# Softmax shift row: one transpose per head into two shift rows, spread by a selector mask

A Trainium2 kernel in raw Bass, reviewed for correctness before it was run.

## The reference

~~~python
import numpy as np
import jax
import jax.numpy as jnp
def _softmax(x, axis=-1):
    return jax.nn.softmax(x, axis=axis)
def _gelu(x):
    return jax.nn.gelu(x, approximate=True)
def _silu(x):
    return jax.nn.silu(x)
def _sigmoid(x):
    return jax.nn.sigmoid(x)
def _layernorm(x, axis=-1, eps=1e-05):
    m = jnp.mean(x, axis=axis, keepdims=True)
    v = jnp.var(x, axis=axis, keepdims=True)
    return (x - m) / jnp.sqrt(v + eps)
def _scatter_add(tgt, idx, src, axis=0):
    return tgt.at[idx].add(src)
def _segment_sum(src, seg, n):
    return jax.ops.segment_sum(src, seg, n)
kernel_name = 'mk_flamingo_gated_d1_seqx_r8_480754'
def setup_inputs(seed: int=0):
    np.random.seed(seed)
    _w = jnp.asarray
    def _rec_inputs():
        import jax
        import jax.numpy as jnp
        _rk = jax.random.key(seed)
        x = 7.22e-05 + 1 * jax.random.normal(jax.random.fold_in(_rk, 1), (2, 256, 128), jnp.float32)
        _lenS = 256 - jax.random.randint(jax.random.fold_in(_rk, 7), (2,), 0, max(1, 256 // 4) + 1, jnp.int32)
        _lenS2 = 512 - jax.random.randint(jax.random.fold_in(_rk, 8), (2,), 0, max(1, 512 // 4) + 1, jnp.int32)
        _ctx_1024P = jax.random.normal(jax.random.fold_in(_rk, 11), (2, 16, 128), jnp.float32)
        _ctx_1024c = jax.random.dirichlet(jax.random.fold_in(_rk, 511), 0.3 * jnp.ones((16,), jnp.float32), (2, 512))
        _ctx_1024t = jnp.einsum('bsk,bkd->bsd', _ctx_1024c, _ctx_1024P)
        _ctx_1024t = _ctx_1024t * jax.lax.rsqrt(jnp.mean(jnp.square(_ctx_1024t)) + 1e-12) * 0.953939
        ctx_1024 = 4.13588e-05 + 0.999923 * (_ctx_1024t + 0.3 * jax.random.normal(jax.random.fold_in(_rk, 611), (2, 512, 128), jnp.float32))
        _g = jax.random.normal(jax.random.fold_in(_rk, 9001), (2, 1), jnp.float32)
        _g = jnp.sign(_g) * jnp.maximum(jnp.abs(_g), 1.0) + (_g == 0) * 1.0
        g_xattn = _g[0]
        g_ffn = _g[1]
        return (x, ctx_1024, g_xattn, g_ffn)
    x, ctx_1024, g_xattn, g_ffn = _rec_inputs()
    def _L0_xattn_setup():
        import jax, jax.numpy as jnp
        import numpy as np
        HEADS = 8
        DIM_HEAD = 64
        key = jax.random.key(seed)
        ks = jax.random.split(key, 9)
        B, N1, N2, D = (4, 256, 256, 128)
        inner = HEADS * DIM_HEAD
        s_in = 1.0 / np.sqrt(D)
        s_inner = 1.0 / np.sqrt(inner)
        return {'x1': jax.random.normal(ks[0], (B, N1, D), jnp.float32), 'x2': jax.random.normal(ks[1], (B, N2, D), jnp.float32), 'Wq1': jax.random.normal(ks[2], (D, inner), jnp.float32) * s_in, 'Wk1': jax.random.normal(ks[3], (D, inner), jnp.float32) * s_in, 'Wv1': jax.random.normal(ks[4], (D, inner), jnp.float32) * s_in, 'Wk2': jax.random.normal(ks[5], (D, inner), jnp.float32) * s_in, 'Wv2': jax.random.normal(ks[6], (D, inner), jnp.float32) * s_in, 'Wo': jax.random.normal(ks[7], (inner, D), jnp.float32) * s_inner, 'bo': jnp.zeros((D,), jnp.float32)}
    _L0_xattn_all = _L0_xattn_setup()
    _L0_xattn_in = {k: v for k, v in _L0_xattn_all.items() if k in ('Wq1', 'Wk1', 'Wv1', 'Wk2', 'Wv2', 'Wo', 'bo')}
    del _L0_xattn_all
    def _L0_ffn_setup():
        import jax, jax.numpy as jnp
        import numpy as np
        B, S, DIM = (4, 256, 128)
        E, K, HID = (8, 2, 512)
        key = jax.random.key(seed)
        ks = jax.random.split(key, 8)
        init = lambda k, sh: jax.random.normal(k, sh, jnp.float32) * 0.02
        return {'x': jax.random.normal(ks[0], (B, S, DIM), jnp.float32), 'gate_w': init(ks[1], (DIM, E)), 'gate_b': jnp.zeros((E,), jnp.float32), 'w1': init(ks[2], (E, DIM, HID)), 'b1': jnp.zeros((E, HID), jnp.float32), 'w2': init(ks[3], (E, HID, DIM)), 'b2': jnp.zeros((E, DIM), jnp.float32), 'ws1': init(ks[4], (DIM, HID)), 'bs1': jnp.zeros((HID,), jnp.float32), 'ws2': init(ks[5], (HID, DIM)), 'bs2': jnp.zeros((DIM,), jnp.float32)}
    _L0_ffn_all = _L0_ffn_setup()
    _L0_ffn_in = {k: v for k, v in _L0_ffn_all.items() if k in ('gate_w', 'gate_b', 'w1', 'b1', 'w2', 'b2', 'ws1', 'bs1', 'ws2', 'bs2')}
    del _L0_ffn_all
    return {'x': x, 'ctx_1024': ctx_1024, 'g_xattn': g_xattn, 'g_ffn': g_ffn, 'L0_xattn_Wq1': _L0_xattn_in['Wq1'], 'L0_xattn_Wk1': _L0_xattn_in['Wk1'], 'L0_xattn_Wv1': _L0_xattn_in['Wv1'], 'L0_xattn_Wk2': _L0_xattn_in['Wk2'], 'L0_xattn_Wv2': _L0_xattn_in['Wv2'], 'L0_xattn_Wo': _L0_xattn_in['Wo'], 'L0_xattn_bo': _L0_xattn_in['bo'], 'L0_ffn_gate_w': _L0_ffn_in['gate_w'], 'L0_ffn_gate_b': _L0_ffn_in['gate_b'], 'L0_ffn_w1': _L0_ffn_in['w1'], 'L0_ffn_b1': _L0_ffn_in['b1'], 'L0_ffn_w2': _L0_ffn_in['w2'], 'L0_ffn_b2': _L0_ffn_in['b2'], 'L0_ffn_ws1': _L0_ffn_in['ws1'], 'L0_ffn_bs1': _L0_ffn_in['bs1'], 'L0_ffn_ws2': _L0_ffn_in['ws2'], 'L0_ffn_bs2': _L0_ffn_in['bs2']}
def reference(x, ctx_1024, g_xattn, g_ffn, L0_xattn_Wq1, L0_xattn_Wk1, L0_xattn_Wv1, L0_xattn_Wk2, L0_xattn_Wv2, L0_xattn_Wo, L0_xattn_bo, L0_ffn_gate_w, L0_ffn_gate_b, L0_ffn_w1, L0_ffn_b1, L0_ffn_w2, L0_ffn_b2, L0_ffn_ws1, L0_ffn_bs1, L0_ffn_ws2, L0_ffn_bs2):
    import jax
    import jax.numpy as jnp
    def _L0_xattn_ref(x1, x2, Wq1, Wk1, Wv1, Wk2, Wv2, Wo, bo):
        import jax, jax.numpy as jnp
        import numpy as np
        HEADS = 8
        DIM_HEAD = 64
        h, d = (HEADS, DIM_HEAD)
        scale = d ** (-0.5)
        B, N1, _ = x1.shape
        N2 = x2.shape[1]
        def split_heads(t, n):
            return t.reshape(B, n, h, d)
        q1 = split_heads(x1 @ Wq1, N1)
        k1 = split_heads(x1 @ Wk1, N1)
        v1 = split_heads(x1 @ Wv1, N1)
        k2 = split_heads(x2 @ Wk2, N2)
        v2 = split_heads(x2 @ Wv2, N2)
        k = jnp.concatenate([k1, k2], axis=1)
        v = jnp.concatenate([v1, v2], axis=1)
        sim = jnp.einsum('bihd,bjhd->bhij', q1.astype(jnp.float32), k.astype(jnp.float32)) * scale
        attn = jax.nn.softmax(sim, axis=-1)
        out = jnp.einsum('bhij,bjhd->bihd', attn, v)
        out = out.reshape(B, N1, h * d)
        return out @ Wo + bo
    def _L0_ffn_ref(x, gate_w, gate_b, w1, b1, w2, b2, ws1, bs1, ws2, bs2):
        import jax, jax.numpy as jnp
        import numpy as np
        B, S, DIM = (4, 256, 128)
        E, K, HID = (8, 2, 512)
        orig_shape = x.shape
        xf = x.reshape(-1, DIM)
        logits = xf @ gate_w + gate_b
        top_w, top_i = jax.lax.top_k(logits, K)
        gw = jax.nn.softmax(top_w, axis=-1).astype(xf.dtype)
        combine = (gw[:, :, None] * jax.nn.one_hot(top_i, E, dtype=xf.dtype)).sum(axis=1)
        out = jnp.zeros_like(xf)
        for e in range(E):
            h = jax.nn.gelu(xf @ w1[e] + b1[e], approximate=False)
            out = out + combine[:, e:e + 1] * (h @ w2[e] + b2[e])
        shared = jax.nn.gelu(xf @ ws1 + bs1, approximate=False) @ ws2 + bs2
        return (out + shared).reshape(orig_shape)
    x = x + jnp.tanh(g_xattn[0]) * _L0_xattn_ref(_layernorm(x, axis=-1), ctx_1024, L0_xattn_Wq1, L0_xattn_Wk1, L0_xattn_Wv1, L0_xattn_Wk2, L0_xattn_Wv2, L0_xattn_Wo, L0_xattn_bo)
    x = x + jnp.tanh(g_ffn[0]) * _L0_ffn_ref(_layernorm(x, axis=-1), L0_ffn_gate_w, L0_ffn_gate_b, L0_ffn_w1, L0_ffn_b1, L0_ffn_w2, L0_ffn_b2, L0_ffn_ws1, L0_ffn_bs1, L0_ffn_ws2, L0_ffn_bs2)
    return x
_drawn_inputs = setup_inputs
def setup_inputs(seed=0):
    import zlib
    import numpy as np
    out = dict(_drawn_inputs(seed))
    spreads = {'L0_xattn_bo': (0.0, 0.1),
     'L0_ffn_gate_b': (0.0, 0.1),
     'L0_ffn_b1': (0.0, 0.534),
     'L0_ffn_b2': (0.0, 0.1),
     'L0_ffn_bs1': (0.0, 0.409),
     'L0_ffn_bs2': (0.0, 0.1)}
    factors = {}
    for name, (base, spread) in spreads.items():
        noise = np.random.default_rng([zlib.crc32(name.encode()), seed]).standard_normal(out[name].shape)
        drawn = base * np.exp(spread * noise) if base else spread * noise
        out[name] = jnp.asarray(drawn.astype(out[name].dtype))
    for name, factor in factors.items():
        out[name] = (out[name] * factor).astype(out[name].dtype)
    return out
~~~

## The kernel before

This version passed the check below.

Parts that the change does not touch are left out, as marked.

~~~python
from contextlib import ExitStack
from math import log
from struct import pack, unpack
import concourse.bass as bass
from concourse import mybir
F32 = mybir.dt.float32
F16 = mybir.dt.float16
ALU = mybir.AluOpType
ACT = mybir.ActivationFunctionType
AX_X = mybir.AxisListType.X
P = 128
B = 2
T1 = 256
T2 = 512
D = 128
HEADS = 8
DH = 64
INNER = HEADS * DH
PAIRS = HEADS // 2
KEYS = T1 + T2
KT = KEYS // P
QT = T1 // P
NT = B * QT
NH = B * HEADS
E = 8
NE = E + 1
HID = 512
HC = HID // P
NW = 6
WK2, WK1, WQ, WV2, WV1, WO = range(NW)
RING = 4
EORDER = [E] + list(range(E))
EPS = 1e-5
S_ACTV = 64.0
S_W = 1024.0
S_SCORE = S_ACTV * S_ACTV
SHIFT_ROW = S_SCORE
SHIFT_PAIR, = unpack("<f", pack("<ee", SHIFT_ROW, SHIFT_ROW))
P_SCALE = S_ACTV
SHIFT_P = log(P_SCALE) * DH ** 0.5
NONE = -3.0e38
PICKED = 3.0e38
ST_LAG = 2
HI_LAG = 3
PV_LAG = 4
FFN0 = NH + ST_LAG
NF = B * NE
STEPS = FFN0 + NF + 4
TAIL0 = [HEADS + PV_LAG, NH + PV_LAG + 1]
BIAS_STEP = 10
EARLY = 3
FSPLIT0 = 15
TAIL_O0, TAIL_O1, TAIL_WO, TAIL_X, TAIL_GATE, TAIL_COMB, TAIL_B2 = TAIL_STAGES = (0, 1, 2, 4, 5, 7, 8)
def late_items(i, q):
# ... lines 55 to 58 left out
    return range(n, n + counts[2 * i + q])
def place(h):
    return h % 2 * PAIRS + h // 2
def tail_of(i):
# ... lines 63 to 73 left out
LAST_V = 2
ITEMS = plan_items()
NI = len(ITEMS)
WARM_START, WARM_LAYERNORM, WARM_STEP = 14, 9, 8
LATE_PLAN = [(2, 2), (2, 1), (0, 1), (0, 1)]
LATE_SLOT = [1, 2, 3, 1, 2, 1, 2, 3, 3]
LATE = len(LATE_SLOT)
SLOT = [(n - (NI - LATE)) % 4 for n in range(NI - LATE)] + LATE_SLOT
def before(n, slot):
    return max([m + 1 for m in range(n) if SLOT[m] == slot], default=0)
SPLIT_BEFORE = {1: [WK2, WK1], 2: [WQ], 5: [WV2], 8: [WV1], 10: [WO]}
SPLIT_ORDER = [w for n in sorted(SPLIT_BEFORE) for w in SPLIT_BEFORE[n]]
BY_POOL = [WV2, WO]
SPLIT_AT = {w: sum(1 for v in SPLIT_ORDER[:SPLIT_ORDER.index(w) + 1] if v not in BY_POOL) for w in SPLIT_ORDER}
GROUPS = [[(0, 1), (1, PAIRS)], [(0, 2), (2, PAIRS)]]
def group_of(b, p):
    return max(p0 for p0, _ in GROUPS[b] if p0 <= p)
LO_LAST = NH - 1
# ... lines 92 to 95 left out
HB = 3
SHARED_LO = range(NF - 1, NF)
# ... lines 98 to 115 left out
MISC = plan_misc()
def block_kernel(nc, x, ctx_in, g_xattn, g_ffn, Wq1, Wk1, Wv1, Wk2, Wv2, Wo, bo,
                 gate_w, gate_b, w1, b1, w2, b2, ws1, bs1, ws2, bs2, out):
    stack = ExitStack()
    with stack:
        def sb(name, shape, dt):
            return stack.enter_context(nc.sbuf_tensor(name, shape, dt))
        def sem(name):
            return stack.enter_context(nc.semaphore(name))
        x_sb = sb("x_sb", [P, NT, D], F32)
        prob_all = sb("prob", [P, 2 * 2 * 3 * T1], F32)
        ctx_sb = prob_all[:, 0:B * T2 // P * D].rearrange("p (t d) -> p t d", d=D)
        prob_one = prob_all[:, 0:2 * 3 * T1].rearrange("p (a t n) -> p a t n", a=2, t=3)
        prob_two = prob_all[:, 2 * 3 * T1:].rearrange("p (a t n) -> p a t n", a=2, t=3)
        def prob(j, g):
            return (prob_one, prob_two)[g][:, j % 2]
        xT = sb("xT", [P, 2, B * T1], F16)
        cT = sb("cT", [P, 2, B * T2], F16)
        ring = sb("ring", [P, RING, 2, 512], F32)
        wa = sb("wa", [P, 2, NW, 512], F16)
        wf = sb("wf", [P, 2, NE, 2, 512], F16)
        kab = sb("kab", [P, 2, HEADS, KEYS], F16)
        k_a = kab[:, 0]
        k_b = kab[:, 1]
        kflat = kab[:, :, :, :].rearrange("p a h n -> p (a h n)")
        hid = kflat[:, 0:4096].bitcast(F32).rearrange("p (u n) -> p u n", u=2)
        hid_hi = kflat[:, 4096:7168].rearrange("p (u n) -> p u n", u=HB)
        hid_lo = kflat[:, 7168:10240].rearrange("p (u n) -> p u n", u=HB)
        k_nat = sb("k_nat", [P, 2, PAIRS, KEYS], F16)
        qab = sb("qab", [P, 2, HEADS, B * T1], F16)
        q_a = qab[:, 0]
        q_b = qab[:, 1]
        qo = sb("qo", [P, 2, 4, 512], F16)
        q_nat = qo
        oT = qo
        v_hi = sb("v_hi", [P, B * KT, HEADS, DH + 1], F16)
        v_lo = sb("v_lo", [P, B * KT, HEADS, DH], F16)
        p_hi = sb("p_hi", [P, 3, KT, T1], F16)
        p_lo = sb("p_lo", [P, 3, KT, T1], F16)
        o_sb = sb("o_sb", [P, NT, INNER], F32)
        xn = sb("xn", [P, NT, D], F32)
        acc = sb("acc", [P, NT, D], F32)
        x2T = sb("x2T", [P, NT * P], F32)
        x2h = sb("x2h", [P, 2, NT * P], F16)
        zeros = sb("zeros", [P, 256], F16)
        ident = sb("ident", [P, P], F32)
        b1_rows = sb("b1_rows", [NE * HC, P], F32)
        b1T = sb("b1T", [P, NE * HC], F32)
        b2_rows = sb("b2_rows", [NE, D], F32)
        gw = sb("gw", [P, E], F32)
        gb = sb("gb", [P, E], F32)
        bo_sb = sb("bo_sb", [P, D], F32)
        gates = sb("gates", [P, 4], F32)
        scales = sb("scales", [P, 2], F32)
        nmax = sb("nmax", [P, NH, QT], F32)
        rsum = sb("rsum", [P, NH, QT], F32)
        stats = sb("stats", [P, 2 * NT, 6], F32)
# ... lines 173 to 191 left out
        banks = stack.enter_context(nc.psum_tensor("banks", [P, 8, 512], F32))
        def span(first, n):
            return banks[:, first:first + 2, :].rearrange("p a n -> p (a n)")[:, 0:n]
        o_ps = banks[:, 6, 0:QT * (DH + 1)].rearrange("p (q d) -> p q d", q=QT)
        misc = banks[:, 7, :]
        ld_x, ld_small, ld_rows = sem("ld_x"), sem("ld_small"), sem("ld_rows")
# ... lines 198 to 260 left out
        def _(sp):
# ... lines 262 to 292 left out
            def stack_k(b, p0, p1):
# ... lines 294 to 298 left out
                for half in range(2):
                    src = slice(DH * half, DH * half + DH)
                    heads = slice(place(2 * p0 + half), place(2 * p1 + half - 2) + 1)
                    sp.dma_start(kab[0:DH, :, heads, :],
                                 k_nat[src, 0:1, p0:p1, :].broadcast_to([DH, 2, p1 - p0, KEYS])).then_inc(done, 16)
                    sp.dma_start(kab[DH:P, 0, heads, :], k_nat[src, 1, p0:p1, :]).then_inc(done, 16)
            def stack_q(p0, p1):
                done = q_st[p0]
                sp.wait_ge(item_lo, ITEMS.index(("q", p1 - 1)) + 1)
                for half in range(2):
                    src = slice(DH * half, DH * half + DH)
                    heads = slice(place(2 * p0 + half), place(2 * p1 + half - 2) + 1)
                    sp.dma_start(qab[0:DH, :, heads, :], q_nat[src, :, p0:p1, :]).then_inc(done, 16)
                    sp.dma_start(qab[DH:P, 0, heads, :], q_nat[src, 0, p0:p1, :]).then_inc(done, 16)
            load_f(0)
            sp.dma_start(gb[:, :], gate_b.partition_broadcast(P)).then_inc(ld_rows, 16)
# ... lines 315 to 322 left out
                load_f(1 + n)
            for j in range(1 + len(GROUPS[0]), RING):
                load_f(j)
            for p0, p1 in GROUPS[1]:
                stack_k(1, p0, p1)
            for j in range(RING, NE):
                load_f(j)
            for b in range(B):
                sp.wait_ge(y_done, QT * NE * (b + 1))
                sp.dma_start(out_d[b], acc[:, QT * b:QT * b + QT, :]).then_inc(stored, 16)
            sp.wait_ge(stored, 16 * B)
        @block.gpsimd
        def _(pool):
            n = 0
            def link(ins):
                nonlocal n
                n += 1
                ins.then_inc(pool_chain, 1)
                pool.wait_ge(pool_chain, n)
            nc.gpsimd.memset(c_mhalf[:, :], -0.5).then_inc(consts, 1)
            link(nc.gpsimd.memset(ident[:, :], 0.0))
            nc.gpsimd.affine_select(out=ident[:, :], in_=ident[:, :], compare_op=ALU.not_equal, fill=1.0,
                                    base=0, pattern=[[-1, P]], channel_multiplier=1).then_inc(consts, 1)
            pool.wait_ge(consts, 2)
            nc.gpsimd.memset(k_b[DH:DH + 1, :, :].bitcast(F32), SHIFT_PAIR).then_inc(consts, 1)
            pool.wait_ge(consts, 3)
            pool.wait_ge(var_ready, 1)
            nc.gpsimd.tensor_tensor(rstd[:, 0:NT], vare[:, 0:NT], c_mhalf[:, 0:NT], ALU.pow).then_inc(rstd_ready, 1)
            pool.wait_ge(rstd_ready, 1)
            nc.gpsimd.memset(v_hi[:, :, :, DH:DH + 1], S_ACTV).then_inc(consts, 1)
            link(nc.gpsimd.memset(c_sw[:, :], S_W))
            link(nc.gpsimd.memset(c_e[:, :], 2.718281828459045))
            nc.gpsimd.memset(logit[:, :, :], NONE).then_inc(consts, 1)
            nc.gpsimd.memset(pick8[:, :, :], NONE).then_inc(consts, 1)
            nc.gpsimd.memset(comb[:, :, :], 1.0).then_inc(consts, 1)
            def split_early(j):
                pool.wait_ge(ld_f[j], 32)
                src = ring_f(j).rearrange("p a n -> p (a n)")
                hi = wf[:, 0, EORDER[j], :, :].rearrange("p a n -> p (a n)")
                s_w = c_sw[:, :].broadcast_to([P, 2 * 512])
                nc.gpsimd.tensor_tensor(hi, src, s_w, ALU.mult).then_inc(e_hi, 1)
                pool.wait_ge(e_hi, j + 1)
                nc.gpsimd.tensor_tensor(src, src, s_w, ALU.mult).then_inc(e_scaled, 1)
                pool.wait_ge(e_scaled, j + 1)
                nc.gpsimd.tensor_tensor(wf[:, 1, EORDER[j], :, :].rearrange("p a n -> p (a n)"), src, hi,
                                        ALU.subtract).then_inc(e_lo, 1)
            def split_by_pool(w):
                n = BY_POOL.index(w)
                s_w = c_sw[:, :].broadcast_to([P, 512])
                pool.wait_ge(ld_w[w], 16)
                nc.gpsimd.tensor_tensor(wa[:, 0, w, :], ring_a(w), s_w, ALU.mult).then_inc(wp_hi, 1)
                pool.wait_ge(wp_hi, n + 1)
                nc.gpsimd.tensor_tensor(ring_a(w), ring_a(w), s_w, ALU.mult).then_inc(wp_scaled, 1)
                pool.wait_ge(wp_scaled, n + 1)
                nc.gpsimd.tensor_tensor(wa[:, 1, w, :], ring_a(w), wa[:, 0, w, :], ALU.subtract).then_inc(wp_lo, 1)
            split_by_pool(WV2)
            split_early(0)
            pool.wait_ge(tanh_done, 1)
            pool.wait_ge(ld_small, 48)
            link(nc.gpsimd.tensor_scalar(bo_sb[:, :], bo_sb[:, :], gates[:, 2:3], None, ALU.mult))
            pool.wait_ge(xn_ready, NT)
            for t in range(NT):
                nc.gpsimd.tensor_tensor(x_sb[:, t, :], x_sb[:, t, :], bo_sb[:, :], ALU.add).then_inc(xb_done, 1)
            def prob_lo(j, g):
                pool.wait_ge(ph_act, 2 * j + g + 1)
                n = lo_tiles(j) if g else 3
                dst = slice(3 * g, 3 * g + n)
                nc.gpsimd.tensor_tensor(p_lo[:, j % 3, dst, :], prob(j, g)[:, 0:n, :], p_hi[:, j % 3, dst, :],
                                        ALU.subtract).then_inc(pl_done, 1)
            for j in range(1, EARLY):
# ... lines 393 to 395 left out
            for i in range(STEPS):
# ... lines 397 to 400 left out
                for b, s in tail_of(i - 1):
                    if s == TAIL_WO:
                        t = NT + QT * b
                        pool.wait_ge(var_ready, 2 + b)
                        nc.gpsimd.tensor_tensor(rstd[:, t:t + QT], vare[:, t:t + QT], c_mhalf[:, t:t + QT],
                                                ALU.pow).then_inc(rstd_ready, 1)
                    if s == TAIL_GATE:
                        pool.wait_ge(gexp_go, b + 1)
                        nc.gpsimd.tensor_tensor(gexp[:, QT * b:QT * b + QT], c_e[:, :],
                                                gdiff[:, QT * b:QT * b + QT], ALU.pow).then_inc(gexp_done, 1)
                k = i - FFN0 - 1
                if 0 <= k < NF:
                    pool.wait_ge(hh_done, hi_count(k) + 1)
                    c0, c1 = hid_parts(k)[0]
                    cols = slice(c0 * T1, c1 * T1)
# ... lines 416 to 418 left out
        def _(act):
# ... lines 420 to 453 left out
            def exp_half(j, g):
# ... lines 455 to 457 left out
                nc.scalar.activation(prob(j, g), span(2 + 2 * g, 3 * T1).rearrange("p (t n) -> p t n", t=3), ACT.Exp,
                                     scale=DH ** -0.5 / S_SCORE).then_inc(exp_done, 1)
            def make_hi(j, g):
                act.wait_ge(exp_done, 2 * j + g + 1)
# ... lines 462 to 464 left out
            for i in range(STEPS):
# ... lines 466 to 470 left out
                for b, s in tail_of(i - 1):
                    if s in (TAIL_O0, TAIL_O1):
                        act.wait_ge(misc_ps, MISC[(s, b)] + 1)
                        t = QT * b + s
                        nc.scalar.activation(oT[:, 0, t, :], misc, ACT.Copy, scale=S_ACTV).then_inc(misc_hi, 1)
                    if s == TAIL_X:
                        act.wait_ge(misc_ps, MISC[(s, b)] + 1)
                        nc.scalar.activation(x2h[:, 0, b * T1:(b + 1) * T1], misc[:, 0:T1], ACT.Copy,
                                             scale=S_ACTV).then_inc(misc_hi, 1)
# ... lines 480 to 507 left out
        def _(dve):
# ... lines 509 to 514 left out
            def settle():
                dve.wait_ge(dve_chain, n_chain)
            def link(ins):
                mark(ins)
                settle()
            def row_statistics(src, first, tiles):
# ... lines 521 to 526 left out
                nc.vector.tensor_scalar(vare[:, first:first + tiles], mv[:, first:first + tiles, 1], EPS, None,
                                        ALU.add).then_inc(var_ready, 1)
            def normalise_rows(src, first, tiles, phase):
                dve.wait_ge(rstd_ready, phase)
                for t in range(tiles):
                    nc.vector.tensor_scalar(xn[:, (first + t) % NT, :], src[:, t, :], mv[:, first + t, 0:1],
                                            rstd[:, first + t:first + t + 1], ALU.subtract,
                                            ALU.mult).then_inc(xn_ready, 1)
            def split_a(w):
                dve.wait_ge(w_hi, SPLIT_AT[w])
                nc.vector.scalar_tensor_tensor(out=wa[:, 1, w, :], in0=ring_a(w), scalar=S_W, in1=wa[:, 0, w, :],
                                               op0=ALU.mult, op1=ALU.subtract).then_inc(w_lo, 1)
            def item_of(n):
                item = ITEMS[n]
# ... lines 541 to 580 left out
            def normalise(j):
                b, h = divmod(j, HEADS)
                settle()
                nc.vector.tensor_tensor(o_sb[:, QT * b:QT * b + QT, h * DH:(h + 1) * DH], o_ps[:, :, 0:DH],
                                        rsum[:, j, :].unsqueeze(2).broadcast_to([P, QT, DH]),
                                        ALU.mult).then_inc(o_done, 1)
            def lo_of_misc(dst, hi, n):
                nc.vector.scalar_tensor_tensor(out=dst, in0=misc[:, 0:n], scalar=S_ACTV, in1=hi, op0=ALU.mult,
                                               op1=ALU.subtract).then_inc(misc_done, 1)
            def tail_first(b, s):
# ... lines 591 to 593 left out
                if s == TAIL_COMB:
# ... lines 595 to 604 left out
                    nc.vector.tensor_scalar(comb_s[:, tiles, :], comb[:, tiles, :], scales[:, 1:2], None,
                                            ALU.mult).then_inc(comb_ready, 1)
                    dve.wait_ge(comb_ready, b + 1)
            def tail(b, s):
                nonlocal n_mhi
                tiles = slice(QT * b, QT * b + QT)
                cols = slice(b * T1, (b + 1) * T1)
                dve.wait_ge(misc_ps, MISC[(s, b)] + 1)
                if s in (TAIL_O0, TAIL_O1, TAIL_X):
                    n_mhi += 1
# ... lines 615 to 618 left out
                elif s == TAIL_WO:
                    dve.wait_ge(xb_done, NT)
                    nc.vector.scalar_tensor_tensor(
                        out=acc[:, tiles, :].rearrange("p t d -> p (t d)"), in0=misc[:, 0:QT * D],
                        scalar=scales[:, 0:1], in1=x_sb[:, tiles, :].rearrange("p t d -> p (t d)"),
                        op0=ALU.mult, op1=ALU.add).then_inc(misc_done, 1)
                    dve.wait_ge(misc_done, MISC[(s, b)] + 1 - shifts_before(MISC[(s, b)]))
                    row_statistics(acc[:, tiles, :], NT + QT * b, QT)
                elif s == TAIL_X:
                    link(nc.vector.tensor_copy(x2T[:, cols], misc[:, 0:T1]))
                    lo_of_misc(x2h[:, 1, cols], x2h[:, 0, cols], T1)
                elif s == TAIL_GATE:
                    nc.vector.tensor_tensor(logit[:, tiles, 0:E], misc[:, 0:QT * E].rearrange("p (t e) -> p t e", e=E),
                                            gb[:, :].unsqueeze(1).broadcast_to([P, QT, E]),
                                            ALU.add).then_inc(misc_done, 1)
                    dve.wait_ge(misc_done, MISC[(s, b)] + 1 - shifts_before(MISC[(s, b)]))
                    for t in range(QT * b, QT * b + QT):
                        mark(nc.vector.max(top8[:, t, :], logit[:, t, 0:E]))
                    settle()
                    mark(nc.vector.tensor_copy(pick8[:, tiles, 0:2], top8[:, tiles, 0:2]))
                    nc.vector.tensor_tensor(gdiff[:, tiles], top8[:, tiles, 1], top8[:, tiles, 0],
                                            ALU.subtract).then_inc(gexp_go, 1)
                    mark(nc.vector.tensor_tensor(first[:, tiles, :], logit[:, tiles, 0:E],
                                                 top8[:, tiles, 0:1].broadcast_to([P, QT, E]), ALU.is_equal))
                    settle()
                    for t in range(QT * b, QT * b + QT):
                        mark(nc.vector.match_replace(marked[:, t, :], pick8[:, t, :], logit[:, t, :], PICKED))
                    settle()
                    mark(nc.vector.tensor_scalar(mask[:, tiles, :], marked[:, tiles, 0:E], PICKED, None,
                                                 ALU.is_equal))
                elif s == TAIL_COMB:
                    nc.vector.tensor_copy(combT[:, cols], misc[0:NE, 0:T1]).then_inc(misc_done, 1)
                elif s == TAIL_B2:
                    nc.vector.scalar_tensor_tensor(
                        out=acc[:, tiles, :].rearrange("p t d -> p (t d)"), in0=misc[:, 0:QT * D],
                        scalar=gates[:, 3:4], in1=acc[:, tiles, :].rearrange("p t d -> p (t d)"),
                        op0=ALU.mult, op1=ALU.add).then_inc(misc_done, 1)
                    dve.wait_ge(misc_done, MISC[(s, b)] + 1 - shifts_before(MISC[(s, b)]))
            def shift_out(j):
                dve.wait_ge(misc_ps, MISC[("shift", j)] + 1)
                b, h = divmod(j, HEADS)
                nc.vector.tensor_scalar(q_b[DH:DH + 1, place(h), b * T1:(b + 1) * T1], misc[0:1, 0:T1],
                                        1.0 / SHIFT_ROW, SHIFT_P, ALU.mult, ALU.add).then_inc(shift_done, 1)
            def last_lo(j):
                dve.wait_ge(ph_act, 2 * j + 2)
                n = lo_tiles(j)
                nc.vector.tensor_tensor(p_lo[:, j % 3, 3 + n:6, :], prob(j, 1)[:, n:, :], p_hi[:, j % 3, 3 + n:6, :],
                                        ALU.subtract).then_inc(pd_done, 1)
            for i in range(STEPS):
                k = i - FFN0 - 1
                if 0 <= k < NF:
                    if k >= HB:
                        dve.wait_ge(y_ps, k - HB + 1)
                    for c0, c1 in hid_parts(k):
                        dve.wait_ge(gelu_done, HC * k + c1)
                        cols = slice(c0 * T1, c1 * T1)
                        nc.vector.tensor_copy(hid_hi[:, k % HB, cols], hid[:, k % 2, cols]).then_inc(hh_done, 1)
                    if k in SHARED_LO:
                        dve.wait_ge(hh_done, hi_count(k + 1))
                        nc.vector.tensor_tensor(hid_lo[:, k % HB, cols], hid[:, k % 2, cols],
                                                hid_hi[:, k % HB, cols], ALU.subtract).then_inc(hd_done, 1)
                if i < NH:
                    take_max(i, 0)
                for n in late_items(i, 0):
                    item_of(n)
                for b, s in tail_of(i - 1):
                    tail(b, s)
# ... lines 686 to 700 left out
                if 0 <= k < NF:
                    b, e = k // NE, EORDER[k % NE]
                    dve.wait_ge(y_ps, k + 1)
                    for t in range(QT):
                        if k >= 1:
                            dve.wait_ge(y_done, QT * (k - 1) + t + 1)
                        nc.vector.scalar_tensor_tensor(
                            out=acc[:, QT * b + t, :], in0=banks[:, 4 + k % 2, t * D:(t + 1) * D],
                            scalar=comb_s[:, QT * b + t, e:e + 1], in1=acc[:, QT * b + t, :],
                            op0=ALU.mult, op1=ALU.add).then_inc(y_done, 1)
                j = i - FSPLIT0 - 1
                if EARLY <= j < NE:
                    dve.wait_ge(f_hi, j - EARLY + 1)
                    e = EORDER[j]
                    nc.vector.scalar_tensor_tensor(
                        out=wf[:, 1, e, :, :].rearrange("p a n -> p (a n)"),
                        in0=ring_f(j).rearrange("p a n -> p (a n)"), scalar=S_W,
                        in1=wf[:, 0, e, :, :].rearrange("p a n -> p (a n)"),
                        op0=ALU.mult, op1=ALU.subtract).then_inc(f_lo, 1)
                if i == BIAS_STEP:
                    dve.wait_ge(misc_ps, MISC[("b1", 0)] + 1)
                    nc.vector.tensor_copy(b1T[:, :], misc[:, 0:NE * HC]).then_inc(misc_done, 1)
        @block.tensor
        def _(pe):
            def three(dst, w, a, start=True, stop=True):
                nc.tensor.matmul(dst, w[0], a[0], start=start, stop=False)
                nc.tensor.matmul(dst, w[0], a[1], start=False, stop=False)
                return nc.tensor.matmul(dst, w[1], a[0], start=False, stop=stop)
            def w_pair(w, cols):
                return wa[:, 0, w, cols], wa[:, 1, w, cols]
            def x_pair(cols):
                return xT[:, 0, cols], xT[:, 1, cols]
            def c_pair(cols):
                return cT[:, 0, cols], cT[:, 1, cols]
            def keep_warm(n, bank):
# ... lines 736 to 739 left out
            keep_warm(WARM_START, 2 * SLOT[3])
            pe.wait_ge(consts, 2)
            def read_out(n):
                if n > 0:
                    pe.wait_ge(item_lo, n)
            def item_of(n):
# ... lines 746 to 760 left out
                elif kind == "k":
# ... lines 762 to 767 left out
                    pe.wait_ge(item_lo, ITEMS.index(("tx", 0)) + 1)
                    last = three(dst[:, T2:KEYS], w_pair(WK1, pair), x_pair(slice(b * T1, (b + 1) * T1)))
                elif kind == "q":
                    p = item[1]
                    wait_split(pe, WQ)
                    last = three(dst, w_pair(WQ, slice(p * P, (p + 1) * P)), x_pair(slice(0, B * T1)))
                else:
                    _, b, t = item
                    if t < T2 // P:
                        wait_split(pe, WV2)
                        pe.wait_ge(item_lo, ITEMS.index(("tc", b)) + 1)
                        last = three(dst, c_pair(ctx_cols(b, t)), w_pair(WV2, slice(0, INNER)))
                    else:
                        wait_split(pe, WV1)
                        at = b * T1 + (t - T2 // P) * P
                        last = three(dst, x_pair(slice(at, at + P)), w_pair(WV1, slice(0, INNER)))
                last.then_inc(item_ps, 1)
            for n in range(NI - LATE):
                item_of(n)
            def max_scores(i, q):
                b, h = divmod(i, HEADS)
                if q == 0:
                    pe.wait_ge(k_st[b * PAIRS + group_of(b, h // 2)], 64)
                    pe.wait_ge(q_st[group_of(0, h // 2)], 64)
                if i + q > 0:
                    pe.wait_ge(max_done, QT * i + q)
                h = place(h)
                queries = q_a[:, h, b * T1 + q * P:b * T1 + (q + 1) * P]
                nc.tensor.matmul(span(0, KEYS)[:, 0:T2], queries, k_a[:, h, 0:T2], start=True, stop=True)
                nc.tensor.matmul(span(0, KEYS)[:, T2:KEYS], queries, k_a[:, h, T2:KEYS], start=True,
                                 stop=True).then_inc(max_ps, 1)
            def scores(j, g):
                b, h = divmod(j, HEADS)
                if g == 0:
                    pe.wait_ge(shift_done, j + 1)
                if j >= 1:
                    pe.wait_ge(exp_done, 2 * (j - 1) + g + 1)
                h = place(h)
                dst = span(2 + 2 * g, 3 * T1)
                queries = slice(b * T1, (b + 1) * T1)
                for n in range(3):
                    t = 3 * g + n
                    keys = slice(t * P, (t + 1) * P)
                    cols = slice(n * T1, (n + 1) * T1)
                    nc.tensor.matmul(dst[:, cols], k_a[:, h, keys], q_a[:, h, queries], start=True, stop=False)
                    last = nc.tensor.matmul(dst[:, cols], k_b[0:DH + 1, h, keys], q_b[0:DH + 1, h, queries],
                                            start=False, stop=True)
                last.then_inc(score_ps, 1)
            def bank7_free(use):
                n = MISC[use]
                shifts = shifts_before(n)
                if shifts > 0:
                    pe.wait_ge(shift_done, shifts)
                if n - shifts > 0:
                    pe.wait_ge(misc_done, n - shifts)
            def shift_row(i):
                pe.wait_ge(max_done, QT * (i + 1))
                bank7_free(("shift", i))
                for q in range(QT):
                    last = nc.tensor.transpose(misc[0:1, q * P:(q + 1) * P], nmax[:, i, q:q + 1], ident[:, :])
                last.then_inc(misc_ps, 1)
            def values(j, q):
                b, h = divmod(j, HEADS)
                if q == 0:
                    pe.wait_ge(pl_done, pool_lo(j, 0))
                    if j >= 1:
                        pe.wait_ge(o_done, j)
                cols = slice(q * P, (q + 1) * P)
                for t in range(KT):
                    if q == 0 and t == KT // 2:
                        pe.wait_ge(pl_done, pool_lo(j, 1))
                        if j == LO_LAST:
                            pe.wait_ge(pd_done, 1)
                    vh, vl = v_hi[:, b * KT + t, h, :], v_lo[:, b * KT + t, h, :]
                    ph, pl = p_hi[:, j % 3, t, cols], p_lo[:, j % 3, t, cols]
                    nc.tensor.matmul(o_ps[:, q, :], ph, vh, start=(t == 0), stop=False, skip_group_check=True)
                    nc.tensor.matmul(o_ps[:, q, 0:DH], ph, vl, start=False, stop=False, skip_group_check=True)
                    last = nc.tensor.matmul(o_ps[:, q, :], pl, vh, start=False, stop=(t == KT - 1),
                                            skip_group_check=True)
                last.then_inc(pv_ps, 1)
            def tail(b, s):
                bank7_free((s, b))
                if s in (TAIL_O0, TAIL_O1):
                    pe.wait_ge(o_done, HEADS * (b + 1))
                    for c in range(INNER // P):
                        last = nc.tensor.transpose(misc[:, c * P:(c + 1) * P],
                                                   o_sb[:, QT * b + s, c * P:(c + 1) * P], ident[:, :])
                elif s == TAIL_WO:
                    wait_split(pe, WO)
                    for q in range(QT):
                        t = QT * b + q
                        for c in range(INNER // P):
                            cols = slice(c * P, (c + 1) * P)
                            last = three(misc[:, q * D:(q + 1) * D], (oT[:, 0, t, cols], oT[:, 1, t, cols]),
                                         w_pair(WO, cols), start=(c == 0), stop=(c == INNER // P - 1))
                elif s == TAIL_X:
                    pe.wait_ge(xn_ready, NT + QT * (b + 1))
                    for q in range(QT):
                        last = nc.tensor.transpose(misc[:, q * P:(q + 1) * P], xn[:, QT * b + q, :], ident[:, :])
                elif s == TAIL_GATE:
                    pe.wait_ge(ld_rows, 96)
                    for q in range(QT):
                        at = b * T1 + q * P
                        last = nc.tensor.matmul(misc[:, q * E:(q + 1) * E], x2T[:, at:at + P], gw[:, :],
                                                start=True, stop=True)
                elif s == TAIL_COMB:
                    pe.wait_ge(comb_ready, b + 1)
                    for q in range(QT):
                        last = nc.tensor.transpose(misc[0:NE, q * P:(q + 1) * P], comb[:, QT * b + q, :],
                                                   ident[:, :])
                else:
                    for q in range(QT):
                        at = b * T1 + q * P
                        last = nc.tensor.matmul(misc[:, q * D:(q + 1) * D], combT[:, at:at + P], b2_rows[:, :],
                                                start=True, stop=True)
                last.then_inc(misc_ps, 1)
            for i in range(STEPS):
                k = i - FFN0
                if 0 <= k < NF:
# ... lines 887 to 890 left out
                        pe.wait_ge(exp_done, 2 * NH)
                    if k >= 2:
                        pe.wait_ge(gelu_done, HC * (k - 1))
                    if k < EARLY:
                        pe.wait_ge(e_lo, k + 1)
                    elif k < NE:
                        pe.wait_ge(f_lo, k - EARLY + 1)
                    if k % NE == 0:
                        n = MISC[(TAIL_X, b)] + 1
                        pe.wait_ge(misc_done, n - shifts_before(n))
                    tok = slice(b * T1, (b + 1) * T1)
                    for c in range(HC):
                        cols = slice(c * P, (c + 1) * P)
                        last = three(span(2 * (k % 2), HC * T1)[:, c * T1:(c + 1) * T1],
                                     (wf[:, 0, e, 0, cols], wf[:, 1, e, 0, cols]),
                                     (x2h[:, 0, tok], x2h[:, 1, tok]))
                        if c % 2 == 1:
                            last.then_inc(h_ps, 1)
                if i < NH:
                    if i == ST_LAG:
                        read_out(before(late_items(i, 1)[0], 3))
                        keep_warm(WARM_STEP, 6)
                    if i == 0:
                        read_out(before(NI, 0))
                        pe.wait_ge(consts, 7)
                    max_scores(i, 0)
                if 0 <= i - ST_LAG < NH:
                    if i == ST_LAG:
                        read_out(before(NI, 1))
                    scores(i - ST_LAG, 0)
                if 0 <= i - PV_LAG < NH:
                    if i == PV_LAG:
                        read_out(NI)
                    values(i - PV_LAG, 0)
                for n in late_items(i, 0):
                    item_of(n)
                if i < NH:
                    max_scores(i, 1)
                if 1 <= i <= NH:
                    if i == 1:
                        read_out(before(NI - LATE, 3))
                    shift_row(i - 1)
                for n in late_items(i, 1):
                    item_of(n)
                if 0 <= i - ST_LAG < NH:
                    if i == ST_LAG:
                        read_out(before(NI, 2))
                    scores(i - ST_LAG, 1)
                if 0 <= i - PV_LAG < NH:
                    values(i - PV_LAG, 1)
                k = i - FFN0 - 2
                if 0 <= k < NF:
# ... lines 943 to 946 left out
                    for q in range(QT):
                        for c in range(HC):
                            if q == 0 and c == HC // 2 and k in SHARED_LO:
                                pe.wait_ge(hd_done, shared(k) + 1)
                            at = c * T1 + q * P
                            cols = slice(c * P, (c + 1) * P)
                            last = three(banks[:, 4 + k % 2, q * D:(q + 1) * D],
                                         (hid_hi[:, k % HB, at:at + P], hid_lo[:, k % HB, at:at + P]),
                                         (wf[:, 0, e, 1, cols], wf[:, 1, e, 1, cols]),
                                         start=(c == 0), stop=(c == HC - 1))
                    last.then_inc(y_ps, 1)
                if i == BIAS_STEP:
                    pe.wait_ge(ld_rows, 96)
                    bank7_free(("b1", 0))
                    nc.tensor.transpose(misc[:, 0:NE * HC], b1_rows[:, :],
                                        ident[0:NE * HC, 0:NE * HC]).then_inc(misc_ps, 1)
                for b, s in tail_of(i):
                    tail(b, s)
_INS = ['x', 'ctx_1024', 'g_xattn', 'g_ffn', 'L0_xattn_Wq1', 'L0_xattn_Wk1', 'L0_xattn_Wv1', 'L0_xattn_Wk2',
        'L0_xattn_Wv2', 'L0_xattn_Wo', 'L0_xattn_bo', 'L0_ffn_gate_w', 'L0_ffn_gate_b', 'L0_ffn_w1', 'L0_ffn_b1',
        'L0_ffn_w2', 'L0_ffn_b2', 'L0_ffn_ws1', 'L0_ffn_bs1', 'L0_ffn_ws2', 'L0_ffn_bs2']
_OUTS = [((B, T1, D), 'float32')]
def kernel(**inputs):
# ... lines 970 to 975 left out
    for name in _INS:
        a = _np.ascontiguousarray(inputs[name])
        arrays[f"in_{name}_dram"] = a
        args.append(nc.dram_tensor(f"in_{name}_dram", a.shape, _mybir.dt.from_np(a.dtype), kind="ExternalInput").ap())
    for i, (shape, dtype) in enumerate(_OUTS):
        dt = _mybir.dt.from_np(_np.dtype(dtype))
        args.append(nc.dram_tensor(f"out_{i}_dram", shape, dt, kind="ExternalOutput").ap())
# ... lines 983 to 987 left out
~~~

## The change

The per-query softmax shift reaches the score matmul as an extra contraction row. This version transposes both query tiles' negated maxima with one PE transpose into two partitions of bank 7, where it previously used two single-row transposes. One VectorE instruction then adds the offset and multiplies by a constant selector, which holds 1/4096 on its own query block and 0 on the other. This fills two shift rows of `q_b` against two constant rows of `k_b`. The selector sits in unused partitions of `q_b`, so no new SBUF is needed.

~~~diff
--- before.py
+++ after.py
@@ -144,8 +144,9 @@
         k_nat = sb("k_nat", [P, 2, PAIRS, KEYS], F16)
         qab = sb("qab", [P, 2, HEADS, B * T1], F16)
         q_a = qab[:, 0]
         q_b = qab[:, 1]
+        pick_q = q_b[3 * P // 4:3 * P // 4 + QT, 0, :].bitcast(F32).rearrange("p (q n) -> p q n", q=QT)
         qo = sb("qo", [P, 2, 4, 512], F16)
         q_nat = qo
         oT = qo
         v_hi = sb("v_hi", [P, B * KT, HEADS, DH + 1], F16)
@@ -343,10 +344,15 @@
             link(nc.gpsimd.memset(ident[:, :], 0.0))
             nc.gpsimd.affine_select(out=ident[:, :], in_=ident[:, :], compare_op=ALU.not_equal, fill=1.0,
                                     base=0, pattern=[[-1, P]], channel_multiplier=1).then_inc(consts, 1)
             pool.wait_ge(consts, 2)
-            nc.gpsimd.memset(k_b[DH:DH + 1, :, :].bitcast(F32), SHIFT_PAIR).then_inc(consts, 1)
+            nc.gpsimd.memset(k_b[DH:DH + QT, :, :].bitcast(F32), SHIFT_PAIR).then_inc(consts, 1)
             pool.wait_ge(consts, 3)
+            link(nc.gpsimd.memset(pick_q[:, :, :], 0.0))
+            nc.gpsimd.affine_select(out=pick_q[:, :, :], in_=pick_q[:, :, :], compare_op=ALU.not_equal,
+                                    fill=1.0 / SHIFT_ROW, base=0, pattern=[[-1, QT], [0, P]],
+                                    channel_multiplier=1).then_inc(consts, 1)
+            pool.wait_ge(consts, 4)
             pool.wait_ge(var_ready, 1)
             nc.gpsimd.tensor_tensor(rstd[:, 0:NT], vare[:, 0:NT], c_mhalf[:, 0:NT], ALU.pow).then_inc(rstd_ready, 1)
             pool.wait_ge(rstd_ready, 1)
             nc.gpsimd.memset(v_hi[:, :, :, DH:DH + 1], S_ACTV).then_inc(consts, 1)
@@ -656,10 +662,12 @@
                     dve.wait_ge(misc_done, MISC[(s, b)] + 1 - shifts_before(MISC[(s, b)]))
             def shift_out(j):
                 dve.wait_ge(misc_ps, MISC[("shift", j)] + 1)
                 b, h = divmod(j, HEADS)
-                nc.vector.tensor_scalar(q_b[DH:DH + 1, place(h), b * T1:(b + 1) * T1], misc[0:1, 0:T1],
-                                        1.0 / SHIFT_ROW, SHIFT_P, ALU.mult, ALU.add).then_inc(shift_done, 1)
+                nc.vector.scalar_tensor_tensor(
+                    out=q_b[DH:DH + QT, place(h), b * T1:(b + 1) * T1].rearrange("p (q n) -> p q n", q=QT),
+                    in0=misc[0:QT, 0:P].unsqueeze(1).broadcast_to([QT, QT, P]), scalar=SHIFT_P * SHIFT_ROW,
+                    in1=pick_q[:, :, :], op0=ALU.add, op1=ALU.mult).then_inc(shift_done, 1)
             def last_lo(j):
                 dve.wait_ge(ph_act, 2 * j + 2)
                 n = lo_tiles(j)
                 nc.vector.tensor_tensor(p_lo[:, j % 3, 3 + n:6, :], prob(j, 1)[:, n:, :], p_hi[:, j % 3, 3 + n:6, :],
@@ -809,9 +817,9 @@
                     t = 3 * g + n
                     keys = slice(t * P, (t + 1) * P)
                     cols = slice(n * T1, (n + 1) * T1)
                     nc.tensor.matmul(dst[:, cols], k_a[:, h, keys], q_a[:, h, queries], start=True, stop=False)
-                    last = nc.tensor.matmul(dst[:, cols], k_b[0:DH + 1, h, keys], q_b[0:DH + 1, h, queries],
+                    last = nc.tensor.matmul(dst[:, cols], k_b[0:DH + QT, h, keys], q_b[0:DH + QT, h, queries],
                                             start=False, stop=True)
                 last.then_inc(score_ps, 1)
             def bank7_free(use):
                 n = MISC[use]
@@ -822,11 +830,9 @@
                     pe.wait_ge(misc_done, n - shifts)
             def shift_row(i):
                 pe.wait_ge(max_done, QT * (i + 1))
                 bank7_free(("shift", i))
-                for q in range(QT):
-                    last = nc.tensor.transpose(misc[0:1, q * P:(q + 1) * P], nmax[:, i, q:q + 1], ident[:, :])
-                last.then_inc(misc_ps, 1)
+                nc.tensor.transpose(misc[0:QT, 0:P], nmax[:, i, :], ident[:, :]).then_inc(misc_ps, 1)
             def values(j, q):
                 b, h = divmod(j, HEADS)
                 if q == 0:
                     pe.wait_ge(pl_done, pool_lo(j, 0))
@@ -911,9 +917,9 @@
                         read_out(before(late_items(i, 1)[0], 3))
                         keep_warm(WARM_STEP, 6)
                     if i == 0:
                         read_out(before(NI, 0))
-                        pe.wait_ge(consts, 7)
+                        pe.wait_ge(consts, 8)
                     max_scores(i, 0)
                 if 0 <= i - ST_LAG < NH:
                     if i == ST_LAG:
                         read_out(before(NI, 1))
~~~

## The check

The check is the build for the chip, then a run in the instruction-level simulator with its race detector on. The run must end, and the outputs must be finite and agree with the reference within bounds. The ways it can end:

A. it passes
B. a data race: two accesses to the same memory (SBUF, PSUM or DRAM) that nothing orders, a PSUM bank conflict among them
C. a semaphore race: a wait that different increments can meet, or an increment or clear that is not ordered with a wait and can change what the wait sees
D. deadlock or hang: instructions wait on each other for ever, whether the build finds the cycle, the simulator stops, or the run times out
E. NaN or inf turns up in an output or on the way
F. wrong values: finite, but they differ from the reference by more than the check allows
G. a read of memory that was never written or still holds another tile's data, or an access out of bounds
H. the build refuses the kernel: no space, an operand or instruction that the hardware rules do not allow, or a check of the builder such as low-precision accumulation
I. the chip stops the program with an error

## The review, before the run

**Selector storage.** `pick_q` is `q_b[96:98, 0, :]` viewed as fp32, which is 512 fp16 = 256 words = [2, 2, 128]. `stack_q` writes `qab[0:DH, :, heads, :]` (partitions 0–63) and `qab[DH:P, 0, heads, :]`, which is the `q_a` half only. `shift_out` writes partitions 64–65, and the score matmul reads `q_b[0:DH + QT, ...]`. None of these reaches 96–97.

**Selector contents.** The zero memset goes through `link`, so the in-place `affine_select` runs after it. The affine value is p − q. The fill of 1/4096 lands on (0, block 0) and (1, block 1), and the rest stays 0, in the same form as `ident`. This relies on the channel counting from the operand's first partition, since the operand starts at 96. If it counted absolute partitions, the selector would be all zero and the shift would vanish. A shift that is constant per query cancels in the softmax. With layernormed queries the scaled scores are about unit variance, so exp stays far below fp16 overflow. Neither reading would give inf or a visible error.

**`consts` counts.** The increments are c_mhalf 1, ident 2, `k_b` 3, `pick_q` 4, `v_hi` 5, logit 6, pick8 7 and comb 8. Pool waits on 2, 3 and 4 before going on. PE's early `wait_ge(consts, 2)` still means ident, because the third increment is issued only after Pool's own wait on 2. PE's later wait moved from 7 to 8, the full total. `link` keeps its own counter, so the additional call shifts nothing.

**Pool to DVE on `pick_q`.** DVE has no direct wait. PE passes `wait_ge(consts, 8)` at i == 0, before `shift_row(0)` at i == 1, and `shift_out` waits `misc_ps`. The chain is therefore closed. The logit memset reaches DVE over the same path in the passing version.

**Bank 7.** `shift_row` waits `max_done` at `QT * (i + 1)`, so both `nmax` columns exist, and then calls `bank7_free`. There is still one `misc_ps` increment and one `shift_done` increment per head, so `MISC` and `shifts_before` stay valid. `nmax[:, i, :]` is [128, 2] and the output is [2, 128], the same form as the [128, 9] `comb` transpose. DVE reads exactly `misc[0:2, 0:128]`, all of it written.

**Shift rows.** Each `shift_out(j)` writes both rows over all 256 columns of its head and batch. `scores` waits `shift_done` at j + 1, so no NaN bytes are read. The `k_b` memset covers partitions 64–65 for all heads and keys, and `stack_k` writes only `k_a` above partition 63. The later `hid` views over `kab` are gated by `exp_done` at 2·NH, as before.

**Numerics.** The old form was nmax·2⁻¹² + SHIFT_P. The new form is (nmax + SHIFT_P·4096)·2⁻¹². Scaling by a power of two leaves the rounding unchanged. The off-block entry is finite × 0, and 4096 × 0 adds nothing. Contraction over 66 rows is legal.

**Operand rules for the new VectorE instruction.** This place deserves the least trust. `in0` is PSUM at partition 0, `in1` is SBUF at partition 96, and the output is SBUF at partition 64. The Trainium skill's VectorE page describes the back end's start-partition refusal as comparing the SBUF inputs of such an instruction, and here there is only one. There is also only one PSUM input. The old `tensor_scalar` already moved data from partition 0 to 64. All start partitions are multiples of 32. The step-0 broadcast leaves two free dims. The other `scalar_tensor_tensor` calls shown use one free dim, so the two-dim form has no precedent in the visible code. The skill's statement that the three-3-D-pattern layout holds no immediate suggests fewer dims for this form, and two should still fit.

**Deadlock.** The new Pool waits depend only on Pool's own instructions. No tile was added, so space is unchanged.

Chances: A 88%, B 2%, C 1%, D 1%, E 1%, F 2%, G 1%, H 4%, I 0%.

Forecast: A

## The result

The version passed the check. It also gave the right result on a Trainium2 chip.

## An earlier try

An earlier version of this change failed with a data race:

~~~text
RaceCondition: Serialization hazard (Pool instruction with Q7 core 0 reading SBUF partitions 96-111 then Pool instruction with Q7 core 6 reading SBUF partitions 96-111): the earlier instruction is Pool instruction #11 and engine Pool is only synchronized with Pool instructions through #10 when the current instruction issues; two Q7 cores both reading, or both writing, the same 16 SBUF partitions at the same time can corrupt data and hang the Pool engine (seen on trn2 hardware). Make the Pool engine wait for the earlier instruction's completion before it issues the current one.
Earlier instruction:
I-155 :  PL TensorScalarAffineSelect out=[dt.float32@qab_set+395264:[[4096, 2], [1, 256]]] in=[R[Pool_val_964689920_156], dt.float32@qab_set+395264:[[4096, 2], [1, 256]]] base=0 pattern=[[-1, 2], [0, 128]] channel_multiplier=1 compare_op=AluOpType.not_equal fill_value=nan  update:S[consts]++1
Current instruction:
I-159 :  PL TensorTensor wait:S[var_ready]>=1 out=[dt.float32@rstd_set:[[8, 128], [1, 4]]] in=[dt.float32@vare_set:[[8, 128], [1, 4]], dt.float32@c_mhalf_set:[[8, 128], [1, 4]]] op=AluOpType.pow  update:S[rstd_ready]++1
~~~

From that version to this one:

~~~diff
--- before.py
+++ after.py
@@ -345,18 +345,19 @@
             nc.gpsimd.affine_select(out=ident[:, :], in_=ident[:, :], compare_op=ALU.not_equal, fill=1.0,
                                     base=0, pattern=[[-1, P]], channel_multiplier=1).then_inc(consts, 1)
             pool.wait_ge(consts, 2)
             nc.gpsimd.memset(k_b[DH:DH + QT, :, :].bitcast(F32), SHIFT_PAIR).then_inc(consts, 1)
             pool.wait_ge(consts, 3)
             link(nc.gpsimd.memset(pick_q[:, :, :], 0.0))
             nc.gpsimd.affine_select(out=pick_q[:, :, :], in_=pick_q[:, :, :], compare_op=ALU.not_equal,
                                     fill=1.0 / SHIFT_ROW, base=0, pattern=[[-1, QT], [0, P]],
                                     channel_multiplier=1).then_inc(consts, 1)
+            pool.wait_ge(consts, 4)
             pool.wait_ge(var_ready, 1)
             nc.gpsimd.tensor_tensor(rstd[:, 0:NT], vare[:, 0:NT], c_mhalf[:, 0:NT], ALU.pow).then_inc(rstd_ready, 1)
             pool.wait_ge(rstd_ready, 1)
             nc.gpsimd.memset(v_hi[:, :, :, DH:DH + 1], S_ACTV).then_inc(consts, 1)
             link(nc.gpsimd.memset(c_sw[:, :], S_W))
             link(nc.gpsimd.memset(c_e[:, :], 2.718281828459045))
             nc.gpsimd.memset(logit[:, :, :], NONE).then_inc(consts, 1)
             nc.gpsimd.memset(pick8[:, :, :], NONE).then_inc(consts, 1)
             nc.gpsimd.memset(comb[:, :, :], 1.0).then_inc(consts, 1)
~~~

## Which parts matter

Each of these was run through the same check:

- the change without its part at lines 347 to 349 (from `nc.gpsimd.memset(k_b[DH:DH + 1, :, :].bitcast(F32), SHIFT_PAIR).then_i`) of the kernel before: deadlocked ("DeadlockException: Deadlock detected! / simulate(): machine quiescent with 32 timeline(s) still parked — deadlock: /   core 0 I-111: parked on SemWait { wait: SyncWait { sync_type: semaphore, id: 136, ant_name: Some("item_lo"), wait_mode: sem_ge_imm, wait_value: Some(23), wait_reg: None }, receive_overhead_ns: 0 }")
- the change without its part at lines 660 to 661 (from `nc.vector.tensor_scalar(q_b[DH:DH + 1, place(h), b * T1:(b + 1) * T1],`) of the kernel before: read memory that it had not written, or went out of bounds ("RuntimeError: Attempt to read data for psum tensor banks (id: 1) accessed memory that's partially uninitialized")
- the change without its part at lines 826 to 828 (from `for q in range(QT):`) of the kernel before: read memory that it had not written, or went out of bounds ("RuntimeError: Attempt to read data for psum tensor banks (id: 1) accessed memory that's partially uninitialized")

## Why

**Pool against Pool.** This is the riskiest place, and the earlier try decides it. The in-place `affine_select` on `pick_q` covers only partitions 96 and 97. The tool message gives that work to Q7 core 0, "reading SBUF partitions 96-111". The next Pool instruction is the `pow` into `rstd` over 128 partitions, and there core 6 reads partitions 96-111.

The two instructions share no bytes, because one reads `qab` and the other reads `vare` and `c_mhalf`. The hazard is two cores on the same 16 partitions at once. The Trainium skill's "GPSIMD Engine Reference" gives the background: consecutive Pool instructions are no barrier between the Q7 cores.

`pool.wait_ge(var_ready, 1)` does not help: VectorE raises that semaphore, and the message prints that wait on the current instruction and still finds Pool synchronized only through its instruction #10. In this version `pool.wait_ge(consts, 4)` stands between them. The fourth `consts` increment belongs to the `affine_select` itself. That one line is the whole difference between the racing try and the passing version.

The existing code already waits after the second and third `consts` steps (`wait_ge(consts, 2)` and `wait_ge(consts, 3)`). The zero memset of `pick_q` goes through `link`, which also waits.

**Count of `consts`.** The increments are c_mhalf, ident, `k_b`, `pick_q`, `v_hi`, logit, pick8 and comb, eight in all, and PE now waits for 8. The run without the Pool part has seven increments against that wait, and it deadlocked.

In PE's code order the loop `for n in range(NI - LATE)` comes first. The `consts` wait at `i == 0` follows, and the late items come after it. The printed waiter is parked on `item_lo` at 23. It would be a victim if item 22 is a late one, because PE could not reach that item. The lines that fix `NI` are left out, and the message does not name the engine.

**Transpose and reader must match.** The new transpose writes `misc[0:QT, 0:P]`, two partitions by 128 columns. The new `shift_out` reads exactly that block, broadcast over `q`. With the old reader kept, `misc[0:1, 0:T1]` asks for columns 128 to 255, which the new transpose does not write. With the old transposes kept, only partition 0 is written, and the new reader also takes partition 1. Both runs ended in a read of partially uninitialized PSUM.

**Semaphores of bank 7.** Each head still raises `misc_ps` once and `shift_done` once, so `MISC` and `shifts_before` keep their meaning.

**Where the selector lives.** The earlier message prints `qab_set+395264:[[4096, 2], [1, 256]]`. 96 × 4096 is 393216, and the remaining 2048 words are the start of the `q_b` half. `stack_q` writes that half only on partitions 0–63, and `shift_out` writes 64–65. The score matmul stops at row 65.

**Numerics.** `(nmax + SHIFT_P * 4096) / 4096` rounds like the old form, because the scaling is a power of two. For each query, the shift row of the other query block adds 4096 × 0. Widening the matmul without widening the `k_b` memset would read unwritten bytes in row 65 (not run).

**Not settled.** A selector that came out all zero might still pass, since a per-query constant cancels in the softmax (not run). The message's core 0 at partition 96 fits counting from the operand's start, but it does not print the selector's values.

## On a chip

The version gave the right result on a Trainium2 chip, so the new VectorE and PE operand shapes ran there. A right run cannot by itself show that Q7 cores never overlap under other timing. For that the case rests on the code's wait and the race detector, whose message says the damage from such an overlap was seen on trn2 hardware.

## The review in hindsight

The forecast A was right. The steps that decided it hold: eight `consts` increments against PE's wait of 8, a reader that takes exactly the block the transpose wrote, and a part of `q_b`, on partitions 96–97, whose bytes no other code touches.

There is one real flaw. The review says only that "Pool waits on 2, 3 and 4 before going on", as part of a count, and never asks what the wait on 4 orders. The earlier try shows that this wait is the difference between a pass and a race. The code shows the place: a two-partition Pool instruction starting at 96 is followed by a 128-partition Pool instruction.

"This place deserves the least trust" was spent on the VectorE operand rules, which no run faulted. Pool's order against itself was the closer call.

## What to carry to other kernels

When a Pool instruction covers only a few partitions that do not start at 0, find the Pool instructions before and after it that touch the same group of 16 partitions, even at other addresses, and look for a wait on Pool's own completion between it and each of them. A wait on another engine's semaphore does not order Pool against itself unless that engine's increment itself comes after the Pool instruction's completion. When an increment is added to a counted semaphore, recount every wait on it. When a producer's output shape changes, change its reader in the same edit, and check partitions and columns separately.
